# A change to a kernel

A Trainium2 kernel in raw Bass. Each change is traced through the code before it is run; then its result is given, and at the end why.

## The inputs

From the reference program:

~~~python
kernel_name = 'mk_seq_postln_d1_jaxref_r4_17ef04'
~~~

The reference program's inputs, by name, type and shape:

~~~text
L0_attn_x: float32 [32, 512, 256]
L0_attn_Wk: float32 [256, 256]
L0_attn_Wv: float32 [256, 256]
L0_attn_Wr: float32 [256, 256]
L0_attn_Wo: float32 [256, 256]
L0_attn_spatial_decay: float32 [256]
L0_attn_spatial_first: float32 [256]
L0_attn_mix_k: float32 [256]
L0_attn_mix_v: float32 [256]
L0_attn_mix_r: float32 [256]
L0_ffn_attention_mask: float32 [4, 1, 1024, 1024]
L0_ffn_position_ids: int32 [4, 1024]
L0_ffn_router_w: float32 [256, 1]
L0_ffn_router_b: float32 [1]
L0_ffn_wq: float32 [256, 256]
L0_ffn_wk: float32 [256, 256]
L0_ffn_wv: float32 [256, 256]
L0_ffn_wo: float32 [256, 256]
L0_ffn_w1: float32 [256, 1024]
L0_ffn_w2: float32 [1024, 256]
L0_ffn_ln1: float32 [256]
L0_ffn_ln2: float32 [256]
~~~

## The kernel

This version passes the check below. Parts that the changes do not touch are left out, as marked.

~~~python
import concourse.bass as bass
from concourse import mybir
from contextlib import ExitStack
import numpy as np
def rwkv_then_selected_block_kernel(nc, x_chan, w_attn, columns, mask_rows, positions,
                                    router_w, router_b, w_qk, w_v, w_o, w_up, w_down,
                                    out):
    fp32 = mybir.dt.float32
    i32 = mybir.dt.int32
    u32 = mybir.dt.uint32
    ALU = mybir.AluOpType
    ACT = mybir.ActivationFunctionType
    AX = mybir.AxisListType
    P = 128
    B, C, T = x_chan.shape
    CC = C // P
    TJ = T // P
    HALF = C // 4
    EPS = 1e-5
    RING = 4
    DEN_EXP = 32
    LN2 = 0.6931471805599453
    K = T // 8
    KC = K - 1
    NP = B // 2
    H, HD = 16, 16
    F = w_up.shape[1]
# ... lines 28 to 33 stand in the diff
    MB = positions.shape[1] // TJ
    TWO_PI_INV = 0.15915494309189535
    C1, C2, C3 = 6.28125, 0.0019340515136718750, 1.2556659146474e-06
    PI = 3.1415925
    HALF_PI = 1.5707963267948966
    MAGIC = 12582912.0
    NEG = -3.0e38
    ctx = ExitStack()
    with ctx:
        def sb(name, shape, dt=fp32):
            return ctx.enter_context(nc.sbuf_tensor(name, shape, dt))
        def sem(name):
            return ctx.enter_context(nc.semaphore(name))
        wa = sb("wa", [P, 4, CC, C])
        wqk = sb("wqk", [P, CC, 2 * C])
        wv = sb("wv", [P, CC, C])
        wo = sb("wo", [P, CC, C])
        ident = sb("ident", [P, P])
        cols = sb("cols", [P, 4 * CC + 3])
        uw = cols[:, 0:2 * CC].rearrange("p (a c) -> p a c", c=CC)
        gains = cols[:, 2 * CC:4 * CC].rearrange("p (a c) -> p a c", c=CC)
        mix = cols[:, 4 * CC:4 * CC + 3]
        euw = sb("euw", [P, 2, CC])
        ewb = sb("ewb", [P, CC, T])
        rwb = sb("rwb", [P, C])
        rwst = sb("rwst", [P, 8])
        rbb = sb("rbb", [P, 1])
        mhalf = sb("mhalf", [P, 2 * TJ])
        zero_col = sb("zero_col", [P, 1])
        lnbias = sb("lnbias", [P, 2])
        MEAN, VAR, DOT, VE, VN, S1, S2 = range(7)
        stats_all = sb("stats_all", [P, B, TJ, 7])
        weights = sb("weights", [P, TJ, B])
        meansq = sb("meansq", [P, B, TJ])
        tokval = sb("tokval", [P, B, TJ, 4])
        ptok = sb("ptok", [P, MB * TJ], i32)
        kept = sb("kept", [P, 4, C])
        ARENA = 27520
        arena = sb("arena", [P, ARENA])
        top = [0]
        def place(*shape):
            n = 1
            for s in shape:
                n *= s
            a = arena[:, top[0]:top[0] + n]
            top[0] += n
            assert top[0] <= ARENA, top[0]
            if len(shape) == 2:
                a = a.rearrange("p (a b) -> p a b", b=shape[1])
            elif len(shape) == 3:
                a = a.rearrange("p (a b c) -> p a b c", b=shape[1], c=shape[2])
            return a
        def both(*shape):
            return [place(*shape), place(*shape)]
        xt = [place(TJ, C) for _ in range(RING)]
        st6 = both(TJ, 6)
# ... lines 90 to 112 left out
        ps = ctx.enter_context(nc.psum_tensor("ps", [P, 8, 512], fp32))
# ... lines 114 to 176 left out
        mrt = place(TJ, P)
# ... lines 178 to 254 left out
        rope_part = sem("rope_part")
# ... lines 256 to 277 left out
        mt_turned = sem("mt_turned")
        mt_copied = sem("mt_copied")
        mask_picked = sem("mask_picked")
        mall_done = sem("mall_done")
# ... lines 282 to 288 left out
        rope_done = sem("rope_done")
        vblk_done = sem("vblk_done")
        qk_turned = sem("qk_turned")
        qT_done = sem("qT_done")
        kblk_done = sem("kblk_done")
# ... lines 294 to 318 left out
        hn2_turned = sem("hn2_turned")
        h2T_done = sem("h2T_done")
# ... lines 321 to 365 left out
        def pair(n):
            return At(n // RING, n % RING)
# ... lines 368 to 380 left out
            def had(self, d):
                return not isinstance(self.n, int) or self.n >= d
# ... lines 383 to 386 left out
        def _(sp):
# ... lines 388 to 421 left out
            sp.wait_ge(mt_turned, 3)
# ... lines 423 to 426 left out
        def _(pool):
# ... lines 428 to 484 left out
            def gather_mask(q):
                if q >= 6:
                    pool.wait_ge(mt_turned, q - 2)
# ... lines 488 to 497 left out
            def rope_end(q):
                pool.wait_ge(rope_part, q + 1)
# ... lines 500 to 503 left out
                last.then_inc(rope_done, 1)
            def normed2(q):
                pool.wait_ge(rstd2_done, q + 1)
                if q >= 2:
                    pool.wait_ge(hn2_turned, q - 1)
# ... lines 509 to 614 left out
        def _(pe):
            mm = nc.tensor.matmul
            def keep_warm(bank, count):
                for _ in range(count):
                    mm(ps[:, bank, 0:P], ident[:, :], ident[:, :], start=True, stop=True)
# ... lines 620 to 668 left out
                pe.wait_ge(slots_ready, group + 1)
                for j in range(TJ):
                    nc.tensor.transpose(ps[:, bank, col + j * ns:col + (j + 1) * ns], wseq[0][0:ns, j * P:(j + 1) * P], ident[0:ns, 0:ns])
                for h in range(2):
                    last = mm(ps[h * K:(h + 1) * K, bank, col + TJ * ns:col + TJ * ns + ns // 2], thr_rows[0:ns, :], ident[0:ns, h:ns:2], start=True, stop=True)
                last.then_inc(slots_turned, 1)
            def picks(first, past, bank, col):
                pe.wait_ge(oh_made, past)
                for n in range(first, past):
                    at_v = col + (PICK + 32 * tables_of(first)) * (n - first)
                    for j in range(TJ):
                        last = mm(ps[:, bank, at_v:at_v + 16], oh[:, n, j, :], tok_halves[:, 2 * n:2 * n + 2, j, :], start=(j == 0), stop=(j == TJ - 1))
                    for h in range(tables_of(first)):
                        at_t, table = at_v + 16 + 32 * h, min(2 * n + h, MB - 1)
                        for j in range(TJ):
                            last = mm(ps[:, bank, at_t:at_t + 32], oh[:, n, j, :], trig_halves[:, table * TJ + j, :], start=(j == 0), stop=(j == TJ - 1))
                last.then_inc(values_picked, 1)
            def selection(n):
                if n == 19 or 27 <= n <= 30:
                    pe.wait_ge(clamp_done, n + 1)
                if n == 19:
                    weights_turn(0)
                if n == 27:
                    slots_turn(0, 5, 0)
                if 28 <= n <= 29:
                    picks(3 * (n - 28), 3 * (n - 28) + 3, 4, 0)
                if n == 30:
                    weights_turn(1)
            def selection_read(n):
                if n >= 20:
                    pe.wait_ge(w_copied, 1)
                if n >= 28:
                    pe.wait_ge(slots_copied, 1)
                if n >= 29:
                    pe.wait_ge(values_kept, min(n - 28, 2))
                if n >= 31:
                    pe.wait_ge(w_copied, 2)
            pe.wait_ge(ident_made, 2)
            keep_warm(7, 18)
            pe.wait_ge(w_in, 16)
            periods(pe, period)
            last_periods(period, past=B)
            def mask_turn(at):
                pe.wait_ge(mrow_in[at.n % 3], 16 * (at.n // 3 + 1))
                if at.n < 2:
                    pe.wait_ge(num_done, B)
                if at.had(1):
                    pe.wait_ge(mt_copied, at.n)
                if at.had(3):
                    pe.wait_ge(sub_done, at.n - 2)
                for j in range(TJ):
                    last = nc.tensor.transpose(ps[:, 2 + j // 2, 256 + j % 2 * P:256 + (j % 2 + 1) * P],
                                               mrow(at.n)[:, j * P:(j + 1) * P], ident[:, :])
                last.then_inc(mt_turned, 1)
            def mask_pick(at):
                pe.wait_ge(mt_copied, at.n + 1)
# ... lines 725 to 731 stand in the diff
            def project_qk(at):
# ... lines 733 to 739 stand in the diff
                    last = mm(ps[:, qk_bank(at.n), :], hnT[at.par][:, c, :], wqk[:, c, :], start=(c == 0), stop=(c == CC - 1))
                last.then_inc(qk_ready, 1)
            def project_v(at):
                if at.had(3):
                    pe.wait_ge(o_done, at.n - 2)
                for c in range(CC):
                    last = mm(ps[:, 4, 0:C], hnT[at.par][:, c, :], wv[:, c, :], start=(c == 0), stop=(c == CC - 1))
                last.then_inc(v_projected, 1)
            def p_turn(at):
                pe.wait_ge(exp_done, at.n + 1)
                for t in range(4):
                    for c in range(CC):
                        last = nc.tensor.transpose(ps[:, t // 2, (t % 2 * CC + c) * P:(t % 2 * CC + c + 1) * P],
                                                   pr[at.par].rearrange("p h k -> p (h k)")[:, (t * CC + c) * P:(t * CC + c + 1) * P], ident[:, :])
                last.then_inc(p_turned, 1)
            def o_turn(at):
                pe.wait_ge(o_done, at.n + 1)
                selection_b_read(at.n + 3)
                if at.had(1):
                    pe.wait_ge(x1_done, at.n)
                for c in range(CC):
                    last = nc.tensor.transpose(ps[:, 6, c * P:(c + 1) * P], osb[at.par][:, c * P:(c + 1) * P], ident[:, :])
                last.then_inc(o_turned, 1)
            def hn_turn(at):
                pe.wait_ge(hn_made, at.n + 1)
                if at.had(1):
                    pe.wait_ge(hnT_done, at.n)
                if at.had(2):
                    pe.wait_ge(qT_done, at.n - 1)
                    pe.wait_ge(kblk_done, at.n - 1)
                for c in range(CC):
                    last = nc.tensor.transpose(ps[:, 5, c * P:(c + 1) * P], hn[at.par][:, c * P:(c + 1) * P], ident[:, :])
                last.then_inc(hn_turned, 1)
            def scores(at):
                pe.wait_ge(qT_done, at.n + 1)
                pe.wait_ge(kblk_done, at.n + 1)
                if at.had(1):
                    pe.wait_ge(pT_done, at.n)
                pe.wait_ge(mt_copied, min(at.n + 3, NP))
                for b in range(2):
                    for c in range(CC):
                        for t in range(4):
                            rows = slice(32 * t, 32 * t + 32)
                            keys = kblk[at.par][rows, c, :].rearrange("p (h k) -> p h k", h=2)
                            last = mm(ps[b * K:(b + 1) * K, t, c * P:(c + 1) * P].rearrange("p (h k) -> p h k", h=2),
                                      qT[at.par][rows, c, b * K:(b + 1) * K], keys[:, :, b * K:(b + 1) * K], start=True, stop=True)
                last.then_inc(scores_ready, 1)
            def qk_turn(at, hn_before):
                pe.wait_ge(rope_done, at.n + 1)
                pe.wait_ge(hnT_done, hn_before)
                for c in range(4):
                    last = nc.tensor.transpose(ps[:, 5, c * P:(c + 1) * P], rq[at.par][:, c * P:(c + 1) * P], ident[:, :])
                last.then_inc(qk_turned, 1)
            def values(at, v_before):
                pe.wait_ge(pT_done, at.n + 1)
                pe.wait_ge(vblk_done, v_before)
                for b in range(2):
                    for hp in range(H // 2):
                        last = mm(ps[b * K:(b + 1) * K, 4, hp * 34:(hp + 1) * 34], pT[at.par][:, hp % 4 * CC + hp // 4, b * K:(b + 1) * K],
                                  vblk[at.k][:, b, hp * 34:(hp + 1) * 34], start=True, stop=True)
                last.then_inc(pv_ready, 1)
            def project_o(at):
                pe.wait_ge(oT_done, at.n + 1)
                selection_b(at.n + 3)
                for c in range(CC):
                    last = mm(ps[:, 6, 0:C], oT[at.par][:, c, :], wo[:, c, :], start=(c == 0), stop=(c == CC - 1))
# ... lines 806 to 812 stand in the diff
            def selection_b(n):
                if n == 2:
                    picks(6, 8, 6, 256)
                if n == 3:
                    slots_turn(1, 6, 256)
                    weights_turn(2)
                if n == 4:
                    picks(8, 11, 6, 256)
                if n == 6:
                    picks(11, 14, 6, 256)
                if n == 10:
                    slots_turn(2, 6, 256)
                if n == 11:
                    picks(14, NP, 6, 256)
            def selection_b_read(n):
                if n == 3:
                    pe.wait_ge(values_kept, 3)
                if n == 4:
                    pe.wait_ge(slots_copied, 2)
                    pe.wait_ge(w_copied, 3)
                if n == 5:
                    pe.wait_ge(values_kept, 4)
                if n == 7:
                    pe.wait_ge(values_kept, 5)
                if n == 11:
                    pe.wait_ge(slots_copied, 3)
                if n == 12:
                    pe.wait_ge(values_kept, 6)
# ... lines 841 to 882 stand in the diff
            hn_turn(pair(0))
            mask_turn(pair(0))
            project_qk(pair(0))
            project_v(pair(0))
            hn_turn(pair(1))
            mask_pick(pair(0))
            outputs(At(0, B - 1))
            qk_turn(pair(0), 2)
            mask_turn(pair(1))
            mask_pick(pair(1))
            def up(g, first=0, past=FC // 2):
                pe.wait_ge(h2_split, g.n + 1)
                for k in range(first, past):
                    if g.had(1):
                        pe.wait_ge(gelu_done, FC // 2 * (g.n - 1) + k + 1)
                    for h in range(2):
                        chunk = slice((2 * k + h) * P, (2 * k + h + 1) * P)
                        for c in range(CC):
                            for t, (w, x) in enumerate(((wup_hi, h2_hi), (wup_hi, h2_lo), (wup_lo, h2_hi))):
                                last = mm(ps[:, k, h * GP * P:(h + 1) * GP * P], w[:, c, chunk], x[g.par][:, c, :],
                                          start=(c == 0 and t == 0), stop=(c == CC - 1 and t == 2))
                    last.then_inc(up_ready, 1)
            def down(g):
                pe.wait_ge(u_split, g.n + 1)
                u_hi, u_lo = u_of(g)
                if g.had(2):
                    pe.wait_ge(x2_read, GP * (g.n - 1))
                for i in range(GP):
                    for f in range(FC):
                        for t, (x, w) in enumerate(((u_hi, wdn_hi), (u_hi, wdn_lo), (u_lo, wdn_hi))):
                            last = mm(ps[:, 4 + 2 * g.par + i, 0:C], x[:, f, i * P:(i + 1) * P], w[:, f, :],
                                      start=(f == 0 and t == 0), stop=(f == FC - 1 and t == 2))
                    last.then_inc(down_ready, 1)
            def mlp_period(g):
# ... lines 917 to 924 stand in the diff
        def _(act):
            a = nc.scalar
            act.wait_ge(ang_ready, 1)
            a.activation(trt, trn, ACT.Sin).then_inc(sin_done, 1)
            a.preload_act_table_set("natural_log_exp_and_others")
            act.wait_ge(small_in, 3 * 16)
            a.activation(euw[:, :, :], uw, ACT.Exp, scale=1.0 / T).then_inc(eu_made, 1)
            act.wait_ge(consts_made, 4)
            act.wait_ge(w_in, 16)
            a.activation(w1_hi, wa[:, 0:3, 1, :], ACT.Copy).then_inc(w1_rounded, 1)
            def exp_k_of(s):
                act.wait_ge(k_ready, s.n + 1)
                if s.had(1):
                    act.wait_ge(ekv_done, s.n)
                a.activation(ek[:, :, :], psK[:, :, :], ACT.Exp).then_inc(ek_done, 1)
                a.activation(psK[:, :, :], psK[:, :, :], ACT.Exp).then_inc(ekp_done, 1)
            def exp_r_of(s):
                act.wait_ge(r_ready, s.n + 1)
                a.activation(psR[:, :, :], psR[:, :, :], ACT.Exp, scale=-1.0).then_inc(er_done, 1)
            def ln_den_of(s):
                act.wait_ge(den_done, s.n + 1)
                if s.had(2):
                    act.wait_ge(g_ready, s.n - 1)
                a.activation(ld[s.par][:, :, :], den[s.par][:, :, :], ACT.Ln, scale=2.0 ** -DEN_EXP).then_inc(ld_done, 1)
            def ln_gate_of(s):
                act.wait_ge(clamp_done, s.n + 1)
                a.activation(er[s.par][:, :, :], er[s.par][:, :, :], ACT.Ln, bias=1.0).then_inc(ls_done, 1)
            def reciprocal_of(s):
                act.wait_ge(sum_done, s.n + 1)
                a.activation(ld[s.par][:, :, :], ld[s.par][:, :, :], ACT.Exp, scale=-1.0, bias=lnbias[:, 0:1]).then_inc(rec_done, 1)
            def differences_scaled(s):
                act.wait_ge(diff_made, s.n + 1)
                if s.had(2):
                    act.wait_ge(r_ready, s.n - 1)
                for m in range(3):
                    a.activation(xm[s.par][:, m, :], diff[:, :], ACT.Copy, scale=mix[:, m:m + 1])
                a.activation(x1_hi[s.par], xc[s.k][:, 1, :], ACT.Copy).then_inc(scaled, 1)
            def evacuation_of(s):
                act.wait_ge(y_ready, s.n + 1)
                if s.had(RING):
                    act.wait_ge(row_out[s.k], 16 * s.i)
                a.activation(xt[s.k][:, :, :], psY[:, :, :], ACT.Copy).then_inc(y_read, 1)
            def variances_of(s):
                act.wait_ge(aggr_done, s.n + 1)
                a.activation(stat[s.par][:, :, VE], stat[s.par][:, :, VAR], ACT.Copy, bias=EPS)
                a.activation(stat[s.par][:, :, VN], stat[s.par][:, :, VAR], ACT.Copy, scale=1.0 + EPS / 4, bias=EPS * EPS / 4)
                a.activation(stat[s.par][:, :, MEAN], stat[s.par][:, :, MEAN], ACT.Copy, scale=-1.0).then_inc(t2_done, 1)
            def logs_of(s):
                act.wait_ge(t2_done, s.n + 1)
                if s.had(2):
                    act.wait_ge(rows_done, s.n - 1)
                a.activation(stat[s.par][:, :, S1:S2 + 1], stat[s.par][:, :, VE:VN + 1], ACT.Ln).then_inc(logs_done, 1)
            def roots_of(s):
                act.wait_ge(logs_done, s.n + 1)
                a.activation(stat[s.par][:, :, S1:S2 + 1], stat[s.par][:, :, S1:S2 + 1], ACT.Exp, scale=-0.5).then_inc(s2_done, 1)
            def rows_of(s):
# ... lines 981 to 991 left out
            def hnT_copy(at):
                act.wait_ge(hn_turned, at.n + 1)
                if at.had(2):
                    act.wait_ge(v_projected, at.n - 1)
                for c in range(CC):
                    last = a.activation(hnT[at.par][:, c, :], ps[:, 5, c * P:(c + 1) * P], ACT.Copy, scale=gains[:, 0, c:c + 1])
                last.then_inc(hnT_done, 1)
            def period(at):
# ... lines 1000 to 1017 left out
                if isinstance(at.n, int) and at.n == B - 1:
                    hnT_copy(pair(0))
# ... lines 1020 to 1025 left out
            def v_copy(at):
# ... lines 1027 to 1029 left out
                for b in range(2):
                    for h in range(2):
                        dst = vblk[at.k][h * K:(h + 1) * K, b, :].rearrange("p (n d) -> p n d", d=34)[:, :, h * HD:(h + 1) * HD]
                        src = ps[b * K:(b + 1) * K, 4, 0:C].rearrange("p (n d) -> p n d", d=2 * HD)[:, :, h * HD:(h + 1) * HD]
                        last = a.activation(dst, src, ACT.Copy)
                last.then_inc(vblk_done, 1)
            def exp_p(at):
                act.wait_ge(sub_done, at.n + 1)
                if at.n == 0:
                    act.wait_ge(zeros_made, 2 * RING + 2)
                if at.had(2):
                    act.wait_ge(p_turned, at.n - 1)
                a.activation(pr[at.par][:, :, 0:KC], sc[:, :, 0:KC], ACT.Exp).then_inc(exp_done, 1)
            def q_copy(at):
                act.wait_ge(qk_turned, at.n + 1)
                if at.had(2):
                    act.wait_ge(scores_ready, at.n - 1)
                a.activation(qT[at.par].rearrange("p c k -> p (c k)"), ps[:, 5, 0:CC * P], ACT.Copy).then_inc(qT_done, 1)
            def k_copy(at):
                for h in range(2):
                    last = a.activation(kblk[at.par][:, :, h * P:(h + 1) * P], ps[:, 5, CC * P:2 * CC * P].rearrange("p (c k) -> p c k", c=CC),
                                        ACT.Copy, scale=bm[:, h:h + 1])
                last.then_inc(kblk_done, 1)
            def pT_copy(at):
                act.wait_ge(p_turned, at.n + 1)
                if at.had(2):
                    act.wait_ge(pv_ready, at.n - 1)
                a.activation(pT[at.par].rearrange("p n k -> p (n k)"), ps[:, 0:2, :].rearrange("p b k -> p (b k)"), ACT.Copy).then_inc(pT_done, 1)
            def oT_copy(at):
                act.wait_ge(o_turned, at.n + 1)
                a.activation(oT[at.par].rearrange("p c k -> p (c k)"), ps[:, 6, 0:C], ACT.Copy).then_inc(oT_done, 1)
            def norm2_of(at):
                act.wait_ge(x1_done, at.n + 1)
                a.activation(squares, x1[:, at.n, :], ACT.Square, accum_out=norm2[at.par][:, 0:1]).then_inc(ssq2_done, 1)
                act.wait_ge(ssq2_done, at.n + 1)
                a.activation(norm2[at.par][:, 1:2], norm2[at.par][:, 0:1], ACT.Ln, scale=1.0 / C, bias=lnbias[:, 1:2]).then_inc(ln2_done, 1)
                act.wait_ge(ln2_done, at.n + 1)
                a.activation(norm2[at.par][:, 2:3], norm2[at.par][:, 1:2], ACT.Exp, scale=-0.5).then_inc(rstd2_done, 1)
            def weight_rounded(n):
                hi = (wup_hi, wdn_hi)[n // 2]
                part = slice(1024 * (n % 2), 1024 * (n % 2 + 1))
                act.wait_ge(w_staged, 16 * (n // 2 + 1))
                if n == 2:
                    act.wait_ge(mask_picked, NP)
                a.activation(hi.rearrange("p c o -> p (c o)")[:, part], w_stage[:, part], ACT.Copy).then_inc(w_rounded, 1)
            def mask_keep(at):
                act.wait_ge(mask_picked, at.n + 1)
                for b in range(2):
                    block = slice(b * K, (b + 1) * K)
                    last = a.activation(mall[block, at.n, :], ps[block, mask_bank(at.n), 384 + b * K:384 + (b + 1) * K], ACT.Copy)
                last.then_inc(mall_done, 1)
            def h2T_copy(at):
                act.wait_ge(hn2_turned, at.n + 1)
                for c in range(CC):
                    last = a.activation(h2T[:, c, bass.ts(at.n, P)], ps[:, 7, c * P:(c + 1) * P], ACT.Copy, scale=gains[:, 1, c:c + 1])
                last.then_inc(h2T_done, 1)
            def gelu_of(g):
                if g.had(2):
                    act.wait_ge(u_split, g.n - 1)
# ... lines 1089 to 1102 stand in the diff
                    a.preload_act_table(ACT.Gelu_apprx_tanh)
                    gelu_of(At(0, 0, 2))
                if 2 <= n < NP + 2:
                    pT_copy(pair(n - 2))
                if n < NP:
                    v_copy(at)
                if n == 1:
                    variances_of(At(0, B - 1))
                    rows_of(At(0, B - 3))
                    logs_of(At(0, B - 1))
                    rows_of(At(0, B - 2))
# ... lines 1114 to 1130 stand in the diff
            last_periods(period, past=B)
            act.wait_ge(bm_made, 1)
            act.wait_ge(zeros_made, 2 * RING)
            reciprocal_of(At(0, B - 1))
            hnT_copy(pair(1))
            v_copy(pair(0))
            variances_of(At(0, B - 2))
            rows_of(At(0, B - 4))
            logs_of(At(0, B - 2))
            roots_of(At(0, B - 2))
            mask_keep(pair(0))
            evacuation_of(At(0, B - 1))
            q_copy(pair(0))
            k_copy(pair(0))
            mask_keep(pair(1))
            for n in range(1, NP + 4):
                if n == 4:
                    rms_of(2)
                att_period(n)
            for g in range(1, NG):
                gelu_of(At(g // 2, g % 2, 2))
        @block.vector
        def _(dve):
            v = nc.vector
            for k in range(RING):
                v.memset(xs[k][0:HALF, 0:1], 0.0).then_inc(edges_zero, 1)
                v.memset(xs[k][HALF:P, T - 1:T], 0.0).then_inc(edges_zero, 1)
            v.memset(aa[:, :, 0:1], 0.0).then_inc(first_col, 1)
            v.memset(bb[:, :, 0:1], 0.0).then_inc(first_col, 1)
            n_chain = [0]
            def link(ins):
                n_chain[0] += 1
                ins.then_inc(dve_chain, 1)
                dve.wait_ge(dve_chain, n_chain[0])
            HF = HD // 2
            dve.wait_ge(inv_made, HD // 2)
            dve.wait_ge(pos_in, 16)
            link(v.tensor_copy(trt[:, 0, 0:MB * TJ], ptok[:, :]))
            link(v.tensor_tensor(ang.rearrange("p (n d) -> p n d", d=HF), trt[:, 0, 0:MB * TJ].unsqueeze(2).to_broadcast([P, MB * TJ, HF]),
                                 inv[:, :].unsqueeze(1).to_broadcast([P, MB * TJ, HF]), ALU.mult))
            v.tensor_scalar(trn[:, 0, :], ang, TWO_PI_INV, 0.25, ALU.mult, ALU.add)
            link(v.tensor_scalar(trn[:, 1, :], ang, TWO_PI_INV, None, ALU.mult))
            link(v.tensor_scalar(trn, trn, MAGIC, MAGIC, ALU.add, ALU.subtract))
            twice = ang.unsqueeze(1).to_broadcast([P, 2, NT])
            link(v.scalar_tensor_tensor(trt, trn, -C1, twice, ALU.mult, ALU.add))
            link(v.scalar_tensor_tensor(trt, trn, -C2, trt, ALU.mult, ALU.add))
            link(v.scalar_tensor_tensor(trt, trn, -C3, trt, ALU.mult, ALU.add))
            link(v.tensor_scalar(trt[:, 0, :], trt[:, 0, :], HALF_PI, None, ALU.add))
            v.tensor_scalar(trn, trt, PI, -PI, ALU.min, ALU.max).then_inc(ang_ready, 1)
            dve.wait_ge(small_in, 3 * 16)
            dve.wait_ge(chan_in[0], 48)
            v.tensor_tensor(diff[:, :], xc[0][:, 0, :], xs[0][:, :], ALU.subtract).then_inc(diff_made, 1)
            dve.wait_ge(diff_made, 1)
            for m, done in enumerate((None, scaled, mixed)):
                last = v.scalar_tensor_tensor(xm[0][:, m, :], diff[:, :], mix[:, m:m + 1], xs[0][:, :], ALU.mult, ALU.add)
                if done is not None:
# ... lines 1187 to 1410 left out
            def mask_copy(at):
                dve.wait_ge(mt_turned, at.n + 1)
                if at.n == 0:
                    dve.wait_ge(sum_done, B - 1)
                if at.had(1):
                    dve.wait_ge(mask_picked, at.n)
                v.tensor_copy(mrt.rearrange("p (a c) k -> p a (c k)", a=2), ps[:, 2:4, 256:512]).then_inc(mt_copied, 1)
            def softmax_in(at):
                dve.wait_ge(scores_ready, at.n + 1)
                dve.wait_ge(mall_done, at.n + 1)
# ... lines 1421 to 1431 left out
            def rope(at):
# ... lines 1433 to 1435 left out
                if at.had(1):
                    dve.wait_ge(rope_done, at.n)
# ... lines 1438 to 1445 left out
                last.then_inc(rope_part, 1)
# ... lines 1447 to 1467 left out
                    for q in range(8, 11):
                        one_hot(q)
                if n == 5:
                    keep_values(8, 11, 6, 256, 4)
                if n == 6:
                    top_round(2, 1)
                if n == 7:
                    keep_values(11, 14, 6, 256, 5)
                if n == 8:
                    top_round(2, 5)
                if n == 9:
                    top_round(2, 7)
                if n == 10:
                    slots_chosen(2, 1)
                if n == 11:
                    slots_copied_of(2, 6, 256)
                    one_hot(14)
                    one_hot(15)
                if n == 12:
                    keep_values(14, NP, 6, 256, 6)
            def selection_late(n):
                if n == 1:
                    top_round(1, 4)
                    top_round(1, 5)
                    token_halves(1)
                if n == 2:
                    top_round(1, 6)
                    top_round(1, 7)
                    slots_chosen(1, 0)
                    token_weights(2)
                if n == 4:
                    top_round(2, 0)
                    token_halves(2)
                if n == 5:
                    for q in range(11, 14):
                        one_hot(q)
                if n == 6:
                    top_round(2, 2)
                if n == 7:
                    top_round(2, 3)
                    top_round(2, 4)
                if n == 8:
                    top_round(2, 6)
                if n == 9:
                    slots_chosen(2, 0)
                if n == 12:
                    v.tensor_copy(sel[:, 0, :], slotval[:, :, 1])
                    link(v.tensor_tensor(sel[:, 1, :], slotval[:, :, 1], thr[:, :], ALU.is_gt))
                    v.tensor_scalar(sel[:, 1, :], sel[:, 1, :], -1.0, 2.0, ALU.mult, ALU.add)
            def split_h2(g):
                dve.wait_ge(h2T_done, GP * (g.n + 1))
                if g.had(2):
                    dve.wait_ge(up_ready, FC // 2 * (g.n - 1))
                full = h2T[:, :, bass.ts(g.n, GP * P)]
                v.tensor_copy(h2_hi[g.par], full).then_inc(h2_rounded, 1)
                dve.wait_ge(h2_rounded, g.n + 1)
# ... lines 1524 to 1530 stand in the diff
                selection_early(n)
                if 1 <= n < NP + 1:
                    softmax_in(pair(n - 1))
                if 2 <= n < NP + 2:
                    output_of(pair(n - 2))
                if 3 <= n < NP + 3:
                    residual(pair(n - 3))
                selection_late(n)
                if n == NP:
                    split_h2(At(0, 0, 2))
                    split_h2(At(0, 1, 2))
            mask_copy(pair(0))
            rope(pair(0))
            one_hot(6)
            one_hot(7)
            top_round(1, 2)
            top_round(1, 3)
            mask_copy(pair(1))
            statistics_of(At(0, B - 1))
            for n in range(1, NP + 4):
                att_period(n)
            def split_u(g):
                dve.wait_ge(gelu_done, FC // 2 * (g.n + 1))
                u_hi, u_lo = u_of(g)
                if g.n == NG - 1:
                    dve.wait_ge(up_ready, FC // 2 * NG)
                elif g.had(1):
                    dve.wait_ge(down_ready, GP * g.n)
                v.tensor_copy(u_hi, uT[g.par]).then_inc(u_rounded, 1)
                dve.wait_ge(u_rounded, g.n + 1)
                v.tensor_tensor(u_lo, uT[g.par], u_hi.bitcast(fp32), ALU.subtract).then_inc(u_split, 1)
            def mlp_period(g):
                if g.back(-2).below(NG):
                    split_h2(g.back(-2))
                if g.back(-1).below(NG):
                    shares(g.back(-1))
                    split_u(g.back(-1))
                if g.n < NG - 1:
                    finish(g, range(GP))
                else:
                    for i in range(GP):
                        finish(g, range(i, i + 1))
            def shares(g):
                own = slice(GP * g.n, GP * g.n + GP)
                if g.had(2):
                    dve.wait_ge(outr_ready, GP * (g.n - 1))
                weight, rest_of = (sel[:, i, own].unsqueeze(2).to_broadcast([P, GP, C]) for i in range(2))
                v.tensor_tensor(share[g.par], xsel_group(g.n), rest_of, ALU.mult)
                v.tensor_tensor(x2[g.par], x1[:, own, :], weight, ALU.mult).then_inc(x2_weighted, 1)
                dve.wait_ge(x2_weighted, g.n + 1)
                v.tensor_tensor(share[g.par], share[g.par], x2[g.par], ALU.add).then_inc(share_done, 1)
                dve.wait_ge(share_done, g.n + 1)
            def finish(g, part):
                f, past = fst[:, g.par, :, :], GP * g.n + part.stop
                for i in part:
# ... lines 1586 to 1631 left out
~~~

## The check

Each version is built for the chip and then run in the instruction-level simulator with its race detector on. The run must end, and the outputs must be finite and agree with the reference within bounds. A version can fail by a data race, a semaphore race, a deadlock, NaN or inf, wrong values, a read of memory that it has not written, or a refusal by the build. The simulator fills memory that was never written with NaN and refuses most reads of bytes that still belong to an earlier tile.

## Change 1, to the kernel above

~~~diff
--- before.py
+++ after.py
@@ -28,6 +28,7 @@
     FC = F // P
     GP = 2
     NG = NP // GP
+    MASK_ACT = 13
     SEQS = ((0, 16), (16, 28), (28, 32))
     SA = 16
     S = 1024
@@ -725,7 +726,7 @@
                 if at.had(1):
                     pe.wait_ge(mall_done, at.n)
                 if at.n >= 2:
-                    pe.wait_ge(rope_done, at.n)
+                    pe.wait_ge(rope_part, at.n)
                 for j in range(TJ):
                     last = mm(ps[:, mask_bank(at.n), 384:512], mrt[:, j, :], oh32[:, at.n, j, :], start=(j == 0), stop=(j == TJ - 1))
                 last.then_inc(mask_picked, 1)
@@ -733,7 +734,9 @@
                 pe.wait_ge(hnT_done, at.n + 1)
                 if at.had(1):
                     pe.wait_ge(mall_done, at.n + 1)
-                    pe.wait_ge(rope_done, at.n)
+                    pe.wait_ge(rope_part, at.n)
+                if at.n >= 5:
+                    pe.wait_ge(h2T_done, at.n - 4)
                 if at.n == 1:
                     pe.wait_ge(y_read, B)
                 for c in range(CC):
@@ -806,7 +809,9 @@
                 last.then_inc(o_projected, 1)
             def hn2_turn(at, q_before):
                 pe.wait_ge(hn2_made, at.n + 1)
-                pe.wait_ge(rope_done, q_before)
+                pe.wait_ge(rope_part, q_before)
+                if at.had(1):
+                    pe.wait_ge(h2T_done, at.n)
                 for c in range(CC):
                     last = nc.tensor.transpose(ps[:, 7, c * P:(c + 1) * P], hn2[at.par][:, c * P:(c + 1) * P], ident[:, :])
                 last.then_inc(hn2_turned, 1)
@@ -841,42 +846,48 @@
             def att_period(n):
                 at = pair(n)
                 if n + 1 < NP:
+                    mask_turn(pair(n + 1))
+                project_qk(at)
+                if 2 <= n:
+                    p_turn(pair(n - 2))
+                project_v(at)
+                if 3 <= n:
+                    o_turn(pair(n - 3))
+                scores(pair(n - 1))
+                if n + 1 < NP:
                     hn_turn(pair(n + 1))
-                    mask_turn(pair(n + 1))
-                if n < NP:
-                    project_qk(at)
-                if 2 <= n < NP + 2:
+                    mask_pick(pair(n + 1))
+                if 2 <= n:
+                    values(pair(n - 2), n + 1)
+                if 4 <= n:
+                    hn2_turn(pair(n - 4), n + 1)
+                qk_turn(at, min(n + 2, NP))
+                if 3 <= n:
+                    project_o(pair(n - 3))
+                if n == 2:
+                    selection_b(n)
+            def closing_period(n):
+                if n < NP + 2:
                     p_turn(pair(n - 2))
-                if n < NP:
-                    project_v(at)
-                if 3 <= n < NP + 3:
+                if n < NP + 3:
                     o_turn(pair(n - 3))
-                if n >= NP:
-                    pe.wait_ge(qT_done, NP)
-                    pe.wait_ge(kblk_done, NP)
-                    keep_warm(5, 10)
-                if 1 <= n < NP + 1:
+                pe.wait_ge(qT_done, NP)
+                pe.wait_ge(kblk_done, NP)
+                keep_warm(5, 10)
+                if n == NP:
                     scores(pair(n - 1))
-                if n < NP:
-                    qk_turn(at, min(n + 2, NP))
-                if n + 1 < NP:
-                    mask_pick(pair(n + 1))
-                if 4 <= n:
-                    hn2_turn(pair(n - 4), min(n + 1, NP))
-                if 2 <= n < NP + 2:
-                    values(pair(n - 2), min(n + 1, NP))
-                if 4 <= n:
-                    pe.wait_ge(h2T_done, n - 3)
+                hn2_turn(pair(n - 4), NP)
+                if n < NP + 2:
+                    values(pair(n - 2), NP)
+                pe.wait_ge(h2T_done, n - 3)
                 if n == NP + 2:
                     up(At(0, 0, 2), 2, 4)
-                if 3 <= n < NP + 3:
+                if n < NP + 3:
                     project_o(pair(n - 3))
                 if n == NP + 1:
                     pe.wait_ge(w_split, 4)
                     pe.wait_ge(pT_done, NP)
                     up(At(0, 0, 2), 0, 2)
-                if n == 2:
-                    selection_b(n)
             pe.wait_ge(w2_in, 3 * 16)
             pe.wait_ge(clamp_done, B)
             pe.wait_ge(den_done, B)
@@ -917,8 +928,10 @@
                 if g.back(-1).below(NG):
                     up(g.back(-1))
                 down(g)
-            for n in range(1, NP + 4):
+            for n in range(1, NP):
                 att_period(n)
+            for n in range(NP, NP + 4):
+                closing_period(n)
             pe.wait_ge(w_split, 8)
             by_twos(pe, NG, mlp_period)
         @block.scalar
@@ -1089,14 +1102,18 @@
                 for k in range(FC // 2):
                     act.wait_ge(up_ready, FC // 2 * g.n + k + 1)
                     a.activation(uT[g.par][:, 2 * k:2 * k + 2, :].rearrange("p f n -> p (f n)"), ps[:, k, :], ACT.Gelu_apprx_tanh).then_inc(gelu_done, 1)
+            def mask_copy(at):
+                act.wait_ge(mt_turned, at.n + 1)
+                act.wait_ge(mask_picked, at.n)
+                a.activation(mrt.rearrange("p (a c) k -> p a (c k)", a=2), ps[:, 2:4, 256:512], ACT.Copy).then_inc(mt_copied, 1)
             def att_period(n):
                 at = pair(n)
-                if n + 1 < NP:
-                    hnT_copy(pair(n + 1))
                 if n == 2:
                     rows_of(At(0, B - 1))
                 if n == 4:
                     first_part_over(act)
+                if 2 <= n + 1 < MASK_ACT:
+                    mask_copy(pair(n + 1))
                 if 4 <= n:
                     norm2_of(pair(n - 4))
                 if n == NP + 3:
@@ -1114,17 +1131,16 @@
                     roots_of(At(0, B - 1))
                 if 3 <= n < NP + 3:
                     oT_copy(pair(n - 3))
-                if n < NP:
-                    q_copy(at)
-                    k_copy(at)
-                if 4 <= n:
-                    act.wait_ge(hn2_turned, n - 3)
                 if n + 1 < NP:
+                    hnT_copy(pair(n + 1))
                     mask_keep(pair(n + 1))
                 if 4 <= n:
                     h2T_copy(pair(n - 4))
                 if 1 <= n < NP + 1:
                     exp_p(pair(n - 1))
+                if n < NP:
+                    q_copy(at)
+                    k_copy(at)
                 if n in (10, 11, 15, 16):
                     weight_rounded({10: 0, 11: 1, 15: 2, 16: 3}[n])
             periods(act, period)
@@ -1524,7 +1540,7 @@
                 v.tensor_tensor(h2_lo[g.par], full, h2_hi[g.par].bitcast(fp32), ALU.subtract).then_inc(h2_split, 1)
             def att_period(n):
                 at = pair(n)
-                if n + 1 < NP:
+                if MASK_ACT <= n + 1 < NP:
                     mask_copy(pair(n + 1))
                 if n < NP:
                     rope(at)
~~~

### Trace

1. The hunks in order.
   - `MASK_ACT = 13` is a Python constant.
   - `mask_pick` waits on `rope_part` instead of `rope_done`.
   - `project_qk` makes the same swap and gains `h2T_done >= at.n - 4` from n = 5.
   - `hn2_turn` makes the same swap and gains `h2T_done >= at.n`; it writes `ps` bank 7, columns 0:256.
   - PE `att_period` is reordered and split off from `closing_period`; banks 0 to 7 are touched.
   - The PE loops become 1..NP-1 and NP..NP+3.
   - ACT gains `mask_copy` (reads banks 2 and 3, writes `mrt`, increments `mt_copied`).
   - ACT moves `hnT_copy`, `q_copy` and `k_copy`, and drops `act.wait_ge(hn2_turned, n - 3)`.
   - DVE `mask_copy` stays only for pairs 13 and up.

2. `rope_part` for `rope_done`. Does the earlier semaphore still cover the reads of the qk bank? `rope` on DVE ends in `last.then_inc(rope_part, 1)`; Pool's `rope_end` waits for `rope_part` and then increments `rope_done`. The Trainium skill (PSUM) says GpSimd cannot touch PSUM, so what Pool does after `rope_part` is SBUF work. `qk_turn`, which reads `rq`, keeps `rope_done >= at.n + 1`. The body of `rope` is left out, but Pool cannot be a PSUM reader, so the swap keeps the bank ordered.

3. Two engines now increment `mt_copied`. Can a wait be met by different increments? DVE copies pairs 0 and 1 before its loop. ACT copies n+1 = 2..12, and DVE 13..15. ACT's copy of pair 2 waits `mask_picked >= 2`, and pick 1 waited `mt_copied >= 2`, so both DVE increments are past. DVE's copy of pair 13 waits `mask_picked >= 13`, and pick 12 waited `mt_copied >= 13`, so ACT's last increment is past. The increments are a chain across both handovers. Reuse of `mrt` is closed by the same `act.wait_ge(mask_picked, at.n)`.

4. Banks 2 and 3 with ACT as the reader. `mask_turn(n+1)` waits `sub_done >= n - 1`, hence after softmax of pair n-2 has read its scores. `scores(n-1)` waits `mt_copied >= min(n+2, NP)`, which is ACT's copy of pair n+1. At n = 1 that is 3, at n = 7 it is 9, and at n = 15 it is 16 (DVE). PE writes neither bank while the copy reads. Closed.

5. Deadlock, taking a middle trip, n = 7.
   - PE: `mask_turn(8)`, `project_qk(7)` (`hnT_done` 8 and `mall_done` 8 from ACT trip 6, `h2T_done` 3 from trip 7-1 or before), `p_turn(5)` (`exp_done` 6 from trip 6), `project_v(7)`, `o_turn(4)`, `scores(6)`, `hn_turn(8)`, `mask_pick(8)`, `values(5, 8)`, `hn2_turn(3)`, `qk_turn(7)`, `project_o(4)`.
   - ACT: `mask_copy(8)`, `norm2_of(3)`, `pT_copy(5)`, `v_copy(7)`, `oT_copy(4)`, `hnT_copy(8)`, `mask_keep(8)`, `h2T_copy(3)`, `exp_p(6)`, `q_copy(7)`, `k_copy(7)`.
   - `scores(6)` needs `qT_done` 7, which is trip 6's copy. `values(5, 8)` needs `vblk_done` 8, copied before ACT waits for `hn_turned` 9. `qk_turn` needs `hnT_done` 9, which precedes `q_copy`.

   At n = 1, ACT's copy of pair 2 needs `mt_turned` 3 from PE's first call. At n = 16, `closing_period` has `p_turn(14)`, `o_turn(13)`, `scores(15)`, `hn2_turn(12)`, `values(14)`, and ACT supplies them in that order. No cycle appears in the printed waits.

6. Banks 4 and 5. `project_v(7)` waits `o_done` 5, the output read of `values(4)`, the last values before it. `hn_turn(8)` waits `qT_done` 7 and `kblk_done` 7, and `qk_turn(7)` waits `hnT_done` 9. Each writer of the bank has the previous reader's semaphore. Banks 0 and 1 follow `exp_done`, then `pT_done >= n-1` in `scores`. Closed.

7. Bank 7 and the wait that went. ACT formerly ran `act.wait_ge(hn2_turned, n - 3)` before `mask_keep(pair(n + 1))` for n >= 4. What did it order? `hn2_turn(n-4)` writes `ps[:, 7, c * P:(c + 1) * P]`, all 128 partitions. `mask_keep(n+1)` reads `ps[block, mask_bank(at.n), 384 + b * K:...]` on ACT. The definition of `mask_bank` is left out, but printed lines point at it: `mask_pick` must wait for rope's reads from pair 2 on, and `project_qk`, which writes a whole bank, waits for `mall_done >= at.n + 1`, so masks and qk share one bank. `hn2_turn` into bank 7 also waits for rope, and `project_qk` gained `h2T_done`, so that shared bank is 7.

8. Could the mask sit elsewhere? In bank 5, `qk_turn` writes columns 0:512 without a `mall_done` wait and would overwrite 384:512 before the keep. In banks 2 and 3, `mask_turn` would do so. Bank 4 or 6 would not need the rope waits. Bank 7 fits all of them.

9. Is the order closed another way? At n = 4 PE issues `mask_pick(5)` (`mask_picked` 6), `values(2, 5)`, then `hn2_turn(0)`. Its waits are `hn2_made` 1, `rope_part` 5 and, since pair 0 lacks `had(1)`, no `h2T_done`. ACT's `mask_keep(5)` waits only `mask_picked >= 6`. At n = 7 `hn2_turn(3)` adds `h2T_done >= 3`, which is `h2T_copy(2)` from trip 6, earlier than `mask_keep(8)`. At n = 14 it is `h2T_done >= 10`, again trip 13. `hn2_made` rests on `rstd2_done` from `norm2_of(n-4)`, issued on ACT before `mask_keep(n+1)`, so it does not carry the keep either. `mall_done >= n + 2` is first waited for by PE in `project_qk(n+1)`, after `hn2_turn`.

10. So PE writes bank 7 columns 0:256 while ACT reads columns 384:512 of that bank on the same partitions, with nothing between them. The Trainium skill (PSUM) says two engines on one bank and quadrant at once collide even at disjoint columns. Disjoint columns therefore do not excuse it. `h2T_copy` still waits `hn2_turned` itself, but only after the keep.

11. Forecast. The unordered pair exists on trips n = 4 to 14 whatever the timing; the other places closed. The remaining doubt is the hidden `mask_bank`. A PSUM bank race between `mask_keep` and `hn2_turn` is expected first.

Verdict before the run: it fails with a data race (chance of passing: 14 in 100).

### Result

The version failed with a data race.

~~~text
PsumBankConflict: PSUM bank conflict (core 0): PE WRITE(ps) and the earlier Activation READ(ps) both use PSUM bank 7, partitions 0-31, and nothing orders them: the earlier instruction is Activation instruction #715 and engine PE is only synchronized with Activation instructions through #711.
Prior Instruction I-6103 : ACT Activation wait:S[mask_picked]>=6 out=[dt.float32@arena_set+11696:[[27520, 64], [1, 64]]] in=[dt.float32@ps_set+3968:[[4096, 64], [1, 64]], 0, 1, 0] func=ActivationFunctionType.Copy 
Current Instruction I-2972 :  PE Matmult wait:S[rope_part]>=5 out=[dt.float32@ps_set+3584:[[4096, 128], [1, 128]]] in=[dt.float32@ident_set:[[128, 128], [1, 128]], dt.float32@arena_set+17328:[[27520, 128], [1, 128]]] start_tensor_calc=True stop_tensor_calc=True is_transpose=True tile_size=(128, 128) tile_position=(0, 0) 
~~~

## Trying a fix

Steps 9 and 10 found it. The message gives bank 7, Activation #715, `mask_picked` 6 (`mask_keep` of pair 5) and PE `rope_part` 5 (`hn2_turn` of pair 0). PE needs `mall_done` 6 there, so `min(q_before + 1, NP)` on every trip.

~~~diff
--- before.py
+++ after.py
@@ -811,4 +811,5 @@
                 pe.wait_ge(hn2_made, at.n + 1)
                 pe.wait_ge(rope_part, q_before)
+                pe.wait_ge(mall_done, min(q_before + 1, NP))
                 if at.had(1):
                     pe.wait_ge(h2T_done, at.n)
~~~

On trips 4 to 14 the wait asks for n + 2, the count that `mask_keep(pair(n + 1))` brings; from trip 15 the cap holds it at 16. PE has issued `hn_turn` and `mask_pick` before it, and ACT reaches the keep before it needs `hn2_turned` of that trip, so no cycle appears. The next keep follows a later pick, so no uncounted increment races. A fault in left-out lines, or one hidden by the first, remains possible. Chance of passing: 86 in 100.

The patched version passed the check.

The run confirms that the added `mall_done` wait closes the reported conflict and that the schedule ends with correct values in the simulator; the patched version was not run on a chip. The patch cures the fault with a real order. It gives up the overlap of `hn2_turn` with the same trip's `mask_keep` and keeps the rest of the change. Its wait on closing trips asks for a count already reached.

## Why change 1 failed

The deciding rule is that PSUM accesses by two engines are kept apart per bank and 32-partition quadrant, so disjoint columns do not help; it comes from the Trainium skill's PSUM page. In the passing kernel ACT ran `act.wait_ge(hn2_turned, n - 3)` before `mask_keep`, so the transpose finished before the read. By that page a chip is harmed too if the accesses overlap: a collision error, and readers mostly get wrong data.

The trace in hindsight. The forecast was right, and steps 9 and 10 decided it. Step 1's "only for pairs 13 and up" holds inside DVE's `att_period` alone, since DVE still copies pairs 0 and 1 outside it, as step 3 says. Recounted, the range n = 4 to 14 holds by the printed waits, if `mask_bank` gives bank 7 for those pairs too: at n = 15 no keep follows, and `project_qk(15)` has already waited for `mall_done` 16. Steps 7 and 8 inferred bank 7 from the waits, with `mask_bank` left out; the message settles that for pair 5. Step 5's "in that order" for n = 16 is not exact: ACT issues `norm2_of(12)`, on which `hn2_turn(12)` rests, before `pT_copy(14)`, which `scores(15)` waits for; no cycle follows from it. Step 5's search for a cycle relied on printed waits; the failing run did not test it to the end, and the patched version's pass shows no deadlock in the simulator.

To carry over. When a reordering drops a wait between two engines, list every pair of accesses to one PSUM bank and 32-partition quadrant that it kept apart, and look for a semaphore that orders each pair anew, even where the columns are disjoint.
